# A change to a kernel

A Trainium2 kernel in raw Bass. Each change is traced through the code before it is run; then its result is given, and at the end why.

## The inputs

From the reference program:

~~~python
kernel_name = 'mk_gnn_ffn_d1_gnn_r32_b0f516'
~~~

The reference program's inputs, by name, type and shape:

~~~text
x: float32 [3125, 256]
src: int32 [53125]
dst: int32 [53125]
L0_gnn_Wq: float32 [256, 256]
L0_gnn_bq: float32 [256]
L0_gnn_Wk: float32 [256, 256]
L0_gnn_bk: float32 [256]
L0_gnn_Wv: float32 [256, 256]
L0_gnn_bv: float32 [256]
L0_gnn_Wskip: float32 [256, 256]
L0_gnn_bskip: float32 [256]
L0_gnn_ln1_g: float32 [256]
L0_gnn_ln1_b: float32 [256]
L0_gnn_W1: float32 [256, 1024]
L0_gnn_b1: float32 [1024]
L0_gnn_W2: float32 [1024, 256]
L0_gnn_b2: float32 [256]
L0_gnn_ln2_g: float32 [256]
L0_gnn_ln2_b: float32 [256]
L0_ffn_Wr: float32 [256, 8]
L0_ffn_br: float32 [8]
L0_ffn_W1: float32 [8, 256, 256]
L0_ffn_b1: float32 [8, 256]
L0_ffn_g1: float32 [8, 256]
L0_ffn_be1: float32 [8, 256]
L0_ffn_m1: float32 [8, 256]
L0_ffn_v1: float32 [8, 256]
L0_ffn_W2: float32 [8, 256, 256]
L0_ffn_b2: float32 [8, 256]
L0_ffn_g2: float32 [8, 256]
L0_ffn_be2: float32 [8, 256]
L0_ffn_m2: float32 [8, 256]
L0_ffn_v2: float32 [8, 256]
L0_ffn_Wo: float32 [8, 256, 256]
L0_ffn_bo: float32 [8, 256]
~~~

## The kernel

This version passes the check below. Parts that the changes do not touch are left out, as marked.

~~~python
from contextlib import ExitStack
import concourse.bass as bass
from concourse import mybir
F32 = mybir.dt.float32
BF16 = mybir.dt.bfloat16
I32 = mybir.dt.int32
ALU = mybir.AluOpType
ACT = mybir.ActivationFunctionType
AX = mybir.AxisListType
P = 128
N, HID, E = 3125, 256, 53125
H, D = 4, 64
# ... lines 13 to 34 stand in the diff
HALF = 313
HALVES = [(0, HALF), (HALF, GN)]
NE = 8
# ... lines 38 to 42 left out
def project(nc, ctx, io, keep):
    c = ExitStack()
    with c:
        def sb(name, shape, dt=F32):
            return c.enter_context(nc.sbuf_tensor(name, shape, dt))
        def pb(name, shape):
            return c.enter_context(nc.psum_tensor(name, shape, F32))
        def sem(name):
            return ctx.enter_context(nc.semaphore(name))
# ... lines 52 to 57 left out
        mv = sb("mv", [BP, NB, 2])
# ... lines 59 to 63 left out
        q32 = sb("q32", [BP, 2, HID])
        r32 = sb("r32", [BP, 2, HID])
# ... lines 66 to 96 stand in the diff
        psT = [pb(f"psT{b}", [P, 512]) for b in range(2)]
# ... lines 98 to 104 stand in the diff
        s_tab, s_tabpe = sem("s_tab"), sem("s_tabpe")
        s_st, s_mv, s_ve, s_rs = sem("s_st"), sem("s_mv"), sem("s_ve"), sem("s_rs")
# ... lines 107 to 109 left out
        ident, iotaF, iotaP, one = keep["ident"], keep["iotaF"], keep["iotaP"], keep["one"]
        ones = keep["ones"]
        q3 = keep["q3"]
        x_v = io["x"].rearrange("(t p) d -> p t d", p=BP)
        kv_v = io["kv"].rearrange("(t p) d -> p t d", p=BP)
        res_v = io["res"].rearrange("(t p) d -> p t d", p=BP)
# ... lines 116 to 132 stand in the diff
                    sp.dma_start(pint[0:TP, g, :], lasts[g * TP - 1:(g + 1) * TP - 1, :]).then_inc(s_ed, 16)
            sp.dma_start(xs[:, :, :], x_v).then_inc(s_x, 16)
# ... lines 135 to 141 left out
            sp.dma_start(rec_v, rec[:, :, :]).then_inc(s_rec, 16)
# ... lines 143 to 145 left out
                sp.dma_start(res_v[:, t, :], resst[:, b, :]).then_inc(s_reso[b], 16)
            with sp.Fori(0, NB - 1, 2) as t:
# ... lines 148 to 154 stand in the diff
                sp.wait_ge(s_kvo[b], 16 * ((NB + 1 - b) // 2))
                sp.wait_ge(s_reso[b], 16 * ((NB + 1 - b) // 2))
        @block.gpsimd
        def _(pool):
# ... lines 159 to 165 stand in the diff
            nc.gpsimd.iota(iof[:, :], pattern=[[1, P]], base=0, channel_multiplier=0).then_inc(s_iota, 1)
            nc.gpsimd.memset(mh[:, :], -0.5).then_inc(s_pad, 1)
            nc.gpsimd.memset(kvst[:, :, HID:VO], 0.0).then_inc(s_pad, 1)
            pool.wait_ge(s_pad, 1)
            pool.wait_ge(s_mv, NB)
            nc.gpsimd.tensor_scalar(ve[:, :], mv[:, :, 1], LN_EPS, None, ALU.add).then_inc(s_ve, 1)
# ... lines 172 to 192 left out
        def _(act):
            def part(t, b):
# ... lines 195 to 215 left out
        @block.tensor
        def _(pe):
# ... lines 218 to 229 stand in the diff
                for k in range(KC):
                    last = nc.tensor.transpose(psT[b][:, k * BP:(k + 1) * BP], xn[:, b, k * P:(k + 1) * P],
                                               ident[0:BP, 0:BP])
                last.then_inc(s_tr, 1)
            def products(t, b, fresh):
# ... lines 235 to 237 left out
                for w, ps in ((wqk, psW[b][0]), (wvs, psW[b][1])):
                    for k in range(KC):
                        last = nc.tensor.matmul(ps[0:BP, :], xnT[:, b, k, :], w[:, k, :], start=(k == 0), stop=(k == KC - 1))
# ... lines 241 to 250 left out
                products(t + 1, 1, False)
            products(NB - 1, 0, False)
# ... lines 253 to 265 stand in the diff
            dve.wait_ge(s_iota, 5)
            nc.vector.tensor_copy(iotaP[:, :], iop[:, :]).then_inc(s_const, 1)
            nc.vector.tensor_copy(iotaF[:, :], iof[:, :]).then_inc(s_const, 1)
# ... lines 269 to 298 stand in the diff
            dve.wait_ge(s_x, 16)
            with dve.Fori(0, NB) as t:
# ... lines 301 to 336 left out
                norm(t + 3, 1)
            rows(NB - 3, 0, False)
            norm(NB - 1, 0)
            rows(NB - 2, 1, False)
            rows(NB - 1, 0, False)
# ... lines 342 to 371 stand in the diff
NV = 20
(T_IN, T_TAIL, T_CARRY, T_HEAD, T_IV, T_OUT, T_FAC) = range(1, 8)
NT = 7
def attend(nc, ctx, io, keep):
    c = ExitStack()
    with c:
        def sb(name, shape, dt=F32):
            return c.enter_context(nc.sbuf_tensor(name, shape, dt))
        def pb(name, shape):
            return c.enter_context(nc.psum_tensor(name, shape, F32))
        def sem(name):
            return ctx.enter_context(nc.semaphore(name))
# ... lines 384 to 397 stand in the diff
        nrow = sb("nrow", [R, P + 1])
        F1 = sb("F1", [R, P])
        F2 = sb("F2", [R, P])
        B1 = sb("B1", [R, P])
        Gm = sb("Gm", [R, P])
# ... lines 403 to 406 left out
        carry = sb("carry", [1, H, W + 1])
        back = sb("back", [1, H, W + 1])
        iv = sb("iv", [1, H, W])
        inh = sb("inh", [1, H, W])
        fd = sb("fd", [1, H])
# ... lines 412 to 425 stand in the diff
        s_mv, s_mp = sem("s_maxv"), sem("s_maxp")
        s_nrow, s_exp, s_fx = sem("s_nrow"), sem("s_exp"), sem("s_fx")
# ... lines 428 to 443 stand in the diff
                if not fresh:
                    sp.wait_ge(s_qe, CP * cc - CP)
                    held(sp, s_turn[0])
                    sp.wait_ge(s_noh, cc - 1)
# ... lines 448 to 455 left out
            sp.wait_ge(s_qe, CP * (C - 1))
            sp.wait_ge(s_noh, C - 1)
            sp.dma_start(ohT[0][:, :], drel_row[0:W * P].partition_broadcast(BP)).then_inc(s_bc[0], 16)
        @block.gpsimd
        def _(pool):
# ... lines 461 to 467 stand in the diff
                        pool.wait_ge(s_alpha, CP * cc - CP)
                        held(pool, s_turn[1])
                        pool.wait_ge(s_mp, NT * (cc - 2) + T_IN)
                        held(pool, s_turn[1])
                    nc.gpsimd.tensor_copy(idx[:, par, :], keep["srcI"][:, bass.ds(W * cc, W)]).then_inc(s_idx, 1)
                    nc.gpsimd.tensor_copy(stc[:, par, :, :], keep["startN"][:, bass.ds(W * cc, W)].unsqueeze(1)
                                          .broadcast_to([P, H, W])).then_inc(s_idx, 1)
# ... lines 475 to 484 stand in the diff
                    ).then_inc(s_kv[j], 16)
            walk(pool, at)
# ... lines 487 to 493 stand in the diff
                if not (fresh and j < CP):
                    if jj == 0 and not (isinstance(m, int) and m >= C):
                        act.wait_ge(s_mp, NT * m + T_IN)
                        nc.scalar.activation(nrow[:, 0:P], psM[0:R, P:2 * P], ACT.Copy).then_inc(s_nrow, 1)
                    if jj == 3 and not (isinstance(m, int) and m >= C):
                        act.wait_ge(s_mv, NV * m + V_DIFF)
                        out = kv[:, W * mpar:W * mpar + W, 0:H * HW_].rearrange("p w (h e) -> p h w e", h=H)[:, :, :, D]
                        nc.scalar.activation(out, dif[:, :, :], ACT.Exp, scale=SCALE).then_inc(s_exp, 1)
# ... lines 502 to 513 stand in the diff
                last.then_inc(s_pv, 1)
            walk(act, at)
# ... lines 516 to 574 stand in the diff
            nc.vector.memset(acc[:, 12:NB, :], 0.0).then_inc(s_set, 1)
            nc.vector.memset(nrow[:, P:P + 1], 0.0).then_inc(s_set, 1)
            nc.vector.memset(tails[:, :, :], NEG).then_inc(s_set, 1)
            nc.vector.memset(heads[:, :, :], NEG).then_inc(s_set, 1)
            dve.wait_ge(s_set, 5)
            def build(half, cc, par):
                dve.wait_ge(s_bc[par], 16 * half + 16)
                nc.vector.tensor_scalar(ohT[par][:, :], ohT[par][:, :], iotaP[0:BP, 0:1], None, ALU.is_equal).then_inc(s_oht, 1)
                dve.wait_ge(s_oht, cc + 1)
# ... lines 584 to 601 stand in the diff
                if staged and jj == 1:
                    dve.wait_ge(s_mp, mp + T_TAIL)
                    nc.vector.tensor_copy(tails[:, :, 1:W + 1], psR[0:1, 0:R].rearrange("p (h w) -> p h w", h=H)).then_inc(s_mv, 1)
                    seen(V_TAIL)
# ... lines 606 to 611 left out
                if staged and jj == 2:
# ... lines 613 to 626 left out
                    nc.vector.tensor_scalar(oh0[:, :], iotaF[0:1, 0:BP], dstR[0:1, bass.ds(W * m, 1)], None,
                                            ALU.is_equal).then_inc(s_mv, 1)
                if staged and jj == 3:
                    dve.wait_ge(s_mp, mp + T_OUT)
                    nc.vector.tensor_tensor(dif[:, :, :], alm[:, :, :], psM[:, 256:256 + R].rearrange("p (h w) -> p h w", h=H),
# ... lines 632 to 643 stand in the diff
                    nc.vector.tensor_tensor_scan(out=F1[:, :], data0=nrow[:, 0:P], data1=psM[0:R, 0:P], initial=NEG,
                                                 op0=ALU.add, op1=ALU.max).then_inc(s_mv, 1)
                if staged and jj == 1:
                    dve.wait_ge(s_mp, mp + T_CARRY)
                    nc.vector.tensor_copy(cin[:, :], psR[0:R, 128:129]).then_inc(s_mv, 1)
# ... lines 649 to 654 left out
                if staged and jj == 2:
                    dve.wait_ge(s_mp, mp + T_IV)
                    nc.vector.tensor_copy(bin_[:, :], psR[0:R, 384:385]).then_inc(s_mv, 1)
                    seen(V_BIN)
                    nc.vector.tensor_tensor_scan(out=Gm[:, ::-1], data0=nrow[:, 1:P + 1][:, ::-1], data1=F2[:, ::-1],
# ... lines 660 to 700 stand in the diff
    c = ExitStack()
    with c:
        def sb(name, shape, dt=F32):
            return c.enter_context(nc.sbuf_tensor(name, shape, dt))
        def pb(name, shape):
            return c.enter_context(nc.psum_tensor(name, shape, F32))
        def sem(name):
            return ctx.enter_context(nc.semaphore(name))
        ident, acc, x1, mv3 = keep["ident"], keep["acc"], keep["x1"], keep["mv3"]
# ... lines 710 to 719 left out
        rec = sb("recden", [BP, NB, H])
# ... lines 721 to 729 left out
        mv = sb("mv1", [BP, GU, 2])
# ... lines 731 to 736 left out
        psT = [pb(f"psT2{b}", [P, 512]) for b in range(2)]
# ... lines 738 to 933 left out
def experts(nc, ctx, io, keep):
    c = ExitStack()
    with c:
        def sb(name, shape, dt=F32):
            return c.enter_context(nc.sbuf_tensor(name, shape, dt))
        def pb(name, shape):
            return c.enter_context(nc.psum_tensor(name, shape, F32))
        def sem(name):
            return ctx.enter_context(nc.semaphore(name))
        ident, x1, mv3 = keep["ident"], keep["x1"], keep["mv3"]
# ... lines 944 to 967 left out
        psT = [pb(f"psT3{b}", [P, 512]) for b in range(2)]
# ... lines 969 to 1035 left out
        def _(pe):
# ... lines 1037 to 1070 left out
            def third(g, e):
                q = jobs.index((2, e))
                pe.wait_ge(s_r, JF * NJ * g + JF * q + JF)
                for u in range(GU):
                    n = GU * (e + 1) + u
                    pe.wait_ge(s_cb, IT * g + n - 1)
                    for k in range(KC):
                        last = nc.tensor.matmul(psO[n % 2][0:BP, 0:HID], h2[:, e % 2, k, u * BP:(u + 1) * BP],
                                                we[2][:, e, k, :], start=(k == 0), stop=(k == KC - 1))
                    last.then_inc(s_l3, 1)
            def group(g, fresh, last_group):
                for q, (layer, e) in enumerate(jobs):
# ... lines 1083 to 1086 left out
                    for n, (m, a, b) in enumerate(parts):
                        if q or not fresh:
                            pe.wait_ge(s_r, JF * NJ * g + JF * (q - 1) + n + 1)
                        for k in range(KC):
                            x = xT[:, k, a:b] if layer == 1 else h1[:, e % 2, k, a:b]
                            last = nc.tensor.matmul(psF[n][:, 0:b - a], we[layer - 1][:, e, k, m * P:(m + 1) * P], x,
# ... lines 1093 to 1107 left out
            for k in range(4):
                last = nc.tensor.transpose(psO[0][:, k * NP:(k + 1) * NP], sc[:, k, :], ident[0:NP, 0:NP])
# ... lines 1110 to 1116 left out
        def _(dve):
            dve.wait_ge(s_rs, 1)
            def normal(g, fresh):
                if not fresh:
                    dve.wait_ge(s_tr, GU * g)
                for u in range(GU):
                    row = x1[:, bass.ds(GU * g + u, 1), :].rearrange("p t d -> p (t d)")
                    last = nc.vector.tensor_scalar(xg[:, u, :], row,
# ... lines 1125 to 1147 left out
            def sums(g, fresh):
                if not fresh:
                    dve.wait_ge(s_out, 16 * g)
                for n in range(IT):
                    u, e = n % GU, n // GU - 1
                    dve.wait_ge(s_l3, IT * g + n + 1)
                    ps = psO[n % 2][0:BP, 0:HID]
# ... lines 1155 to 1184 left out
            sums(G - 1, False)
def build(nc, io):
# ... lines 1187 to 1194 stand in the diff
            keep[name] = stack.enter_context(nc.sbuf_tensor("k_" + name, shape, dt))
        sb(ctx, "ident", [P, P])
        sb(ctx, "iotaF", [P, P])
        sb(ctx, "iotaP", [P, 1])
        sb(ctx, "one", [1, 1])
        sb(ctx, "ones", [P, 1])
        sb(ctx, "acc", [BP, NB, H * HW_])
# ... lines 1202 to 1210 stand in the diff
            project(nc, ctx, io, keep)
            attend(nc, ctx, io, keep)
        with ExitStack() as dense:
            sb(dense, "x1", [BP, NB, HID])
            sb(dense, "mv3", [BP, NB, 2])
            keep["we"] = [dense.enter_context(nc.sbuf_tensor(f"k_we{l}", [P, NE, KC, HID], F32)) for l in range(3)]
# ... lines 1217 to 1227 left out
    arrays, io = {}, {}
# ... lines 1229 to 1231 left out
        io[name] = nc.dram_tensor(f"in_{name}", a.shape, _mybir.dt.from_np(a.dtype), kind="ExternalInput").ap()
# ... lines 1233 to 1236 left out
~~~

## The check

Each version is built for the chip and then run in the instruction-level simulator with its race detector on. The run must end, and the outputs must be finite and agree with the reference within bounds. A version can fail by a data race, a semaphore race, a deadlock, NaN or inf, wrong values, a read of memory that it has not written, or a refusal by the build. The simulator fills memory that was never written with NaN and refuses most reads of bytes that still belong to an earlier tile.

## Change 1, to the kernel above

~~~diff
--- before.py
+++ after.py
@@ -13,22 +13,25 @@
 FF = 4 * HID
 NB, BP = 25, 125
 KC = HID // P
-TILES = (E + P - 1) // P
-TG, TP = 4, TILES // 4
-STEPS = TILES + NB - 1
-SG, SP_ = 4, STEPS // 4
-W = 20
-C = STEPS // W
-PAIRS = STEPS // 2
-CP = W // 2
-SLOT_PAIRS = 2 * CP
+LT = 2
+TL = LT * P
+TILES = (E + TL - 1) // TL
+TG, TP = 2, TILES // 2
+CP = 9
+C = 26
+STEPS = C * CP
+SG, SP_ = 2, STEPS // 2
+NBX = NB + 1
+W = LT * CP
+RING = 2 * CP
 R = H * W
 KVW = HID + H + HID
 VO = HID + H
 HW_ = D + 1
 NEG = -1.0e30
 FAR = 8192.0
-LAG = 15
+LAG = CP + 5
+NPS = 3
 GU = 5
 G = NB // GU
 GN = GU * BP
@@ -66,31 +69,33 @@
         kvst = sb("kvst", [BP, 2, KVW])
         resst = sb("resst", [BP, 2, HID])
         rest = sb("rest", [BP, 2, HID])
-        dint = sb("dint", [TP, TG, P], I32)
-        sint = sb("sint", [TP, TG, P], I32)
+        dint = sb("dint", [TP, TG, TL], I32)
+        sint = sb("sint", [TP, TG, TL], I32)
         pint = sb("pint", [TP, TG, 1], I32)
         pf = sb("pf", [TP, TG, 1])
-        ne = sb("ne", [TP, TG, P])
-        rec = sb("rec", [TP, TG, 3 * P])
-        io25 = sb("io25", [TP, NB], I32)
-        io25f = sb("io25f", [TP, NB])
-        before = sb("before", [TP, TG, NB])
-        ioS = sb("ioS", [NB, STEPS], I32)
-        ioSf = sb("ioSf", [NB, STEPS])
+        ne = sb("ne", [TP, TG, TL])
+        rec = sb("rec", [TP, TG, 3 * TL])
+        io25 = sb("io25", [TP, NBX], I32)
+        io25f = sb("io25f", [TP, NBX])
+        before = sb("before", [TP, TG, NBX])
+        ioS = sb("ioS", [NBX, STEPS], I32)
+        ioSf = sb("ioSf", [NBX, STEPS])
         ioG = sb("ioG", [SP_, SG], I32)
         ioGf = sb("ioGf", [SP_, SG])
-        first = sb("first", [NB, 1])
-        begun = sb("begun", [NB, STEPS])
+        first = sb("first", [NBX, 1])
+        begun = sb("begun", [NBX, STEPS])
+        tid = sb("tid", [SP_, SG])
         bs = sb("bs", [SP_, SG])
         bm = sb("bm", [SP_, SG])
         tidx = sb("tidx", [SP_, SG], I32)
-        grec = sb("grec", [SP_, SG, 3 * P])
-        drel = sb("drel", [SP_, SG, P])
-        drelb = sb("drelb", [SP_, SG, P], BF16)
-        mins = sb("mins", [SP_, 3, SG])
-        n0row = sb("n0row", [1, STEPS + 1])
-        v1 = sb("v1", [P, STEPS])
-        v2 = sb("v2", [P, STEPS])
+        grec = sb("grec", [SP_, SG, 3 * TL])
+        drel = sb("drel", [SP_, SG, TL])
+        drelb = sb("drelb", [SP_, SG, TL], BF16)
+        mins = sb("mins", [SP_, 3, LT, SG])
+        n0row = sb("n0row", [1, LT * STEPS + 1])
+        pbrow = sb("pbrow", [1, LT * STEPS])
+        v1 = sb("v1", [P, LT * STEPS])
+        v2 = sb("v2", [P, LT * STEPS])
         iop = sb("iop", [P, 1], I32)
         iof = sb("iof", [P, P], I32)
         psW = [[pb(f"psW{b}{k}", [P, 512]) for k in range(2)] for b in range(2)]
@@ -98,7 +103,7 @@
         psX = [pb(f"psX{b}", [P, 512]) for b in range(2)]
         s_x, s_w, s_b = sem("s_x"), sem("s_w"), sem("s_b")
         s_ed, s_rec, s_grec = sem("s_ed"), sem("s_rec"), sem("s_grec")
-        s_drel = sem("s_drel")
+        s_drel, s_tid = sem("s_drel"), sem("s_tid")
         s_kvo = [sem("s_kvo0"), sem("s_kvo1")]
         s_reso = [sem("s_reso0"), sem("s_reso1")]
         s_init, s_iota, s_const = sem("s_init"), sem("s_iota"), sem("s_const")
@@ -116,17 +121,17 @@
         rec_v = io["rec"].rearrange("(g p) d -> p g d", p=TP)
         drel_v = io["drel"].rearrange("(g p) d -> p g d", p=SP_)
         dst, src = io["dst"], io["src"]
-        FULL = 3 * TP * P
-        LAST = (TILES - 1) * P
+        FULL = TP * TL
+        LAST = (TILES - 1) * TL
         block = c.enter_context(nc.Block())
         @block.sync
         def _(sp):
             sp.wait_ge(s_init, 3)
             for t, a in ((dint, dst), (sint, src)):
-                sp.dma_start(t[:, 0:3, :], a[0:FULL].rearrange("(g p l) -> p g l", g=3, p=TP)).then_inc(s_ed, 16)
-                sp.dma_start(t[0:TP - 1, 3, :], a[FULL:LAST].rearrange("(p l) -> p l", l=P)).then_inc(s_ed, 16)
-                sp.dma_start(t[TP - 1:TP, 3, 0:E - LAST], a[LAST:E].rearrange("(p l) -> p l", p=1)).then_inc(s_ed, 16)
-            lasts = dst[0:LAST].rearrange("(t l) -> t l", l=P)[:, P - 1:P]
+                sp.dma_start(t[:, 0, :], a[0:FULL].rearrange("(p l) -> p l", l=TL)).then_inc(s_ed, 16)
+                sp.dma_start(t[0:TP - 1, 1, :], a[FULL:LAST].rearrange("(p l) -> p l", l=TL)).then_inc(s_ed, 16)
+                sp.dma_start(t[TP - 1:TP, 1, 0:E - LAST], a[LAST:E].rearrange("(p l) -> p l", p=1)).then_inc(s_ed, 16)
+            lasts = dst[0:LAST].rearrange("(t l) -> t l", l=TL)[:, TL - 1:TL]
             with nc.allow_non_contiguous_dma(reason="one word per edge tile"):
                 sp.dma_start(pint[1:TP, 0, :], lasts[0:TP - 1, :]).then_inc(s_ed, 16)
                 for g in range(1, TG):
@@ -148,7 +153,7 @@
                 store(t, 0)
                 store(t + 1, 1)
             store(NB - 1, 0)
-            sp.wait_ge(s_tab, 21)
+            sp.wait_ge(s_tab, 18)
             sp.dma_start(drel_v, drelb[:, :, :]).then_inc(s_drel, 16)
             sp.wait_ge(s_drel, 16)
             for b in range(2):
@@ -159,7 +164,7 @@
             nc.gpsimd.memset(dint[:, :, :], int(FAR)).then_inc(s_init, 1)
             nc.gpsimd.memset(sint[:, :, :], 0).then_inc(s_init, 1)
             nc.gpsimd.memset(pint[:, :, :], -1).then_inc(s_init, 1)
-            nc.gpsimd.iota(io25[:, :], pattern=[[BP, NB]], base=0, channel_multiplier=0).then_inc(s_iota, 1)
+            nc.gpsimd.iota(io25[:, :], pattern=[[BP, NBX]], base=0, channel_multiplier=0).then_inc(s_iota, 1)
             nc.gpsimd.iota(ioS[:, :], pattern=[[1, STEPS]], base=0, channel_multiplier=0).then_inc(s_iota, 1)
             nc.gpsimd.iota(ioG[:, :], pattern=[[SP_, SG]], base=0, channel_multiplier=1).then_inc(s_iota, 1)
             nc.gpsimd.iota(iop[:, :], pattern=[[0, 1]], base=0, channel_multiplier=1).then_inc(s_iota, 1)
@@ -218,12 +223,12 @@
             pe.wait_ge(s_const, 4)
             pe.wait_ge(s_tab, 7)
             for g in range(TG):
-                last = nc.tensor.matmul(psX[0][0:NB, 0:1], before[:, g, :], ones[0:TP, 0:1], start=(g == 0), stop=(g == TG - 1))
+                last = nc.tensor.matmul(psX[0][0:NBX, 0:1], before[:, g, :], ones[0:TP, 0:1], start=(g == 0), stop=(g == TG - 1))
             last.then_inc(s_tabpe, 1)
             pe.wait_ge(s_tab, 9)
             for g in range(SG):
-                nc.tensor.matmul(psX[1][0:SP_, g:g + 1], begun[:, g * SP_:(g + 1) * SP_], ones[0:NB, 0:1], start=True, stop=True)
-            nc.tensor.matmul(psX[0][0:1, 0:STEPS], ones[0:NB, 0:1], begun[:, :], start=True, stop=True).then_inc(s_tabpe, 1)
+                nc.tensor.matmul(psX[1][0:SP_, g:g + 1], begun[:, g * SP_:(g + 1) * SP_], ones[0:NBX, 0:1], start=True, stop=True)
+            nc.tensor.matmul(psX[0][0:1, 0:STEPS], ones[0:NBX, 0:1], begun[:, :], start=True, stop=True).then_inc(s_tabpe, 1)
             pe.wait_ge(s_w, 64)
             def rows(t, b):
                 pe.wait_ge(s_xn, t + 1)
@@ -253,13 +258,17 @@
             pe.wait_ge(s_tab, 24)
             pe.wait_ge(s_row, NB)
             for k, ps in ((0, psW[0][0]), (1, psW[0][1]), (2, psW[1][0])):
-                for g in range(SG):
-                    a = drel[:, g, :] if k == 1 else grec[:, g, k * P:(k + 1) * P]
-                    nc.tensor.transpose(ps[:, g * SP_:(g + 1) * SP_], a, ident[0:SP_, 0:SP_])
+                for l in range(LT):
+                    for g in range(SG):
+                        a = drel[:, g, l * P:(l + 1) * P] if k == 1 else grec[:, g, k * TL + l * P:k * TL + (l + 1) * P]
+                        at = l * STEPS + g * SP_
+                        nc.tensor.transpose(ps[:, at:at + SP_], a, ident[0:SP_, 0:SP_])
             for k, ps in ((0, psT[0]), (1, psT[1]), (2, psW[1][1])):
-                for g in range(SG):
-                    last = nc.tensor.matmul(ps[0:1, g * SP_:(g + 1) * SP_], mins[:, k, g:g + 1], ident[0:SP_, 0:SP_],
-                                            start=True, stop=True)
+                for l in range(LT):
+                    for g in range(SG):
+                        at = l * STEPS + g * SP_
+                        last = nc.tensor.matmul(ps[0:1, at:at + SP_], mins[:, k, l, g:g + 1], ident[0:SP_, 0:SP_],
+                                                start=True, stop=True)
             last.then_inc(s_tabpe, 1)
         @block.vector
         def _(dve):
@@ -269,30 +278,32 @@
             nc.vector.memset(ones[:, :], 1.0).then_inc(s_const, 1)
             dve.wait_ge(s_const, 3)
             nc.vector.tensor_scalar(ident[:, :], iotaF[:, :], iotaP[:, 0:1], None, ALU.is_equal).then_inc(s_const, 1)
-            dve.wait_ge(s_ed, 160)
-            nc.vector.tensor_copy(rec[:, :, 0:P], sint[:, :, :]).then_inc(s_tab, 1)
-            nc.vector.tensor_copy(rec[:, :, P:2 * P], dint[:, :, :]).then_inc(s_tab, 1)
+            dve.wait_ge(s_ed, 128)
+            nc.vector.tensor_copy(rec[:, :, 0:TL], sint[:, :, :]).then_inc(s_tab, 1)
+            nc.vector.tensor_copy(rec[:, :, TL:2 * TL], dint[:, :, :]).then_inc(s_tab, 1)
             nc.vector.tensor_copy(pf[:, :, :], pint[:, :, :]).then_inc(s_tab, 1)
             dve.wait_ge(s_tab, 3)
-            nc.vector.tensor_tensor(ne[:, :, 1:P], rec[:, :, P + 1:2 * P], rec[:, :, P:2 * P - 1], ALU.not_equal).then_inc(s_tab, 1)
-            nc.vector.tensor_tensor(ne[:, :, 0:1], rec[:, :, P:P + 1], pf[:, :, :], ALU.not_equal).then_inc(s_tab, 1)
+            nc.vector.tensor_tensor(ne[:, :, 1:TL], rec[:, :, TL + 1:2 * TL], rec[:, :, TL:2 * TL - 1], ALU.not_equal).then_inc(s_tab, 1)
+            nc.vector.tensor_tensor(ne[:, :, 0:1], rec[:, :, TL:TL + 1], pf[:, :, :], ALU.not_equal).then_inc(s_tab, 1)
             dve.wait_ge(s_tab, 5)
-            nc.vector.tensor_scalar(rec[:, :, 2 * P:3 * P], ne[:, :, :], NEG, None, ALU.mult).then_inc(s_tab, 1)
+            nc.vector.tensor_scalar(rec[:, :, 2 * TL:3 * TL], ne[:, :, :], NEG, None, ALU.mult).then_inc(s_tab, 1)
             nc.vector.tensor_copy(io25f[:, :], io25[:, :]).then_inc(s_const, 1)
             nc.vector.tensor_copy(ioSf[:, :], ioS[:, :]).then_inc(s_const, 1)
             nc.vector.tensor_copy(ioGf[:, :], ioG[:, :]).then_inc(s_const, 1)
             dve.wait_ge(s_const, 7)
-            nc.vector.tensor_tensor(before[:, :, :], io25f[:, :].unsqueeze(1).broadcast_to([TP, TG, NB]),
-                                    rec[:, :, 2 * P - 1:2 * P].broadcast_to([TP, TG, NB]), ALU.is_gt).then_inc(s_tab, 1)
+            nc.vector.tensor_tensor(before[:, :, :], io25f[:, :].unsqueeze(1).broadcast_to([TP, TG, NBX]),
+                                    rec[:, :, 2 * TL - 1:2 * TL].broadcast_to([TP, TG, NBX]), ALU.is_gt).then_inc(s_tab, 1)
             dve.wait_ge(s_tabpe, 1)
-            nc.vector.tensor_tensor(first[:, :], psX[0][0:NB, 0:1], iotaP[0:NB, :], ALU.add).then_inc(s_tab, 1)
+            nc.vector.tensor_tensor(first[:, :], psX[0][0:NBX, 0:1], iotaP[0:NBX, :], ALU.add).then_inc(s_tab, 1)
             dve.wait_ge(s_tab, 8)
             nc.vector.tensor_scalar(begun[:, :], ioSf[:, :], first[:, 0:1], None, ALU.is_ge).then_inc(s_tab, 1)
             dve.wait_ge(s_tabpe, 2)
             nc.vector.tensor_scalar(bs[:, :], psX[1][0:SP_, 0:SG], -1.0, None, ALU.add).then_inc(s_tab, 1)
-            nc.vector.tensor_scalar(keep["brow"][:, :], psX[0][0:1, 0:STEPS], -1.0, None, ALU.add).then_inc(s_tab, 1)
+            nc.vector.tensor_scalar(keep["brow"][:, :], psX[0][0:1, 0:STEPS], -1.0, NB - 1.0, ALU.add, ALU.min).then_inc(s_tab, 1)
             dve.wait_ge(s_tab, 11)
-            nc.vector.tensor_tensor(tidx[:, :], ioGf[:, :], bs[:, :], ALU.subtract).then_inc(s_tab, 1)
+            nc.vector.tensor_tensor(tid[:, :], ioGf[:, :], bs[:, :], ALU.subtract).then_inc(s_tid, 1)
+            dve.wait_ge(s_tid, 1)
+            nc.vector.tensor_scalar(tidx[:, :], tid[:, :], TILES - 1.0, None, ALU.min).then_inc(s_tab, 1)
             nc.vector.tensor_scalar(bm[:, :], bs[:, :], -float(BP), None, ALU.mult).then_inc(s_tab, 1)
             nc.vector.memset(n0row[:, :], NEG).then_inc(s_tab, 1)
             nc.vector.memset(one[:, :], 1.0).then_inc(s_tab, 1)
@@ -342,30 +353,37 @@
             dve.wait_ge(s_grec, 64)
             dve.wait_ge(s_tab, 15)
             for g in range(SG):
-                nc.vector.tensor_scalar(drel[:, g, :], grec[:, g, P:2 * P], bm[:, g:g + 1], None, ALU.add).then_inc(s_tab, 1)
-            dve.wait_ge(s_tab, 19)
-            nc.vector.tensor_copy(drelb[:, 0:2, :], drel[:, 0:2, :]).then_inc(s_tab, 1)
-            nc.vector.tensor_copy(drelb[:, 2:4, :], drel[:, 2:4, :]).then_inc(s_tab, 1)
-            nc.vector.tensor_reduce(mins[:, 0, :], grec[:, :, 2 * P:3 * P], AX.X, ALU.min).then_inc(s_tab, 1)
-            nc.vector.tensor_reduce(mins[:, 1, :], grec[:, :, 2 * P + 1:3 * P], AX.X, ALU.min).then_inc(s_tab, 1)
-            nc.vector.tensor_copy(mins[:, 2, :], grec[:, :, 2 * P]).then_inc(s_tab, 1)
+                nc.vector.tensor_scalar(drel[:, g, :], grec[:, g, TL:2 * TL], bm[:, g:g + 1], None, ALU.add).then_inc(s_tab, 1)
+            dve.wait_ge(s_tab, 17)
+            nc.vector.tensor_copy(drelb[:, :, :], drel[:, :, :]).then_inc(s_tab, 1)
+            for l in range(LT):
+                at = 2 * TL + l * P
+                nc.vector.tensor_reduce(mins[:, 0, l, :], grec[:, :, at:at + P], AX.X, ALU.min).then_inc(s_tab, 1)
+                nc.vector.tensor_reduce(mins[:, 1, l, :], grec[:, :, at + 1:at + P], AX.X, ALU.min).then_inc(s_tab, 1)
+                nc.vector.tensor_copy(mins[:, 2, l, :], grec[:, :, at]).then_inc(s_tab, 1)
             nc.vector.memset(keep["fwd"][:, :, :, :], NEG).then_inc(s_tab, 1)
             nc.vector.memset(keep["bwd"][:, :, :, :], NEG).then_inc(s_tab, 1)
             dve.wait_ge(s_tabpe, 3)
-            nc.vector.tensor_copy(keep["srcI"][:, :], psW[0][0][:, 0:STEPS])
-            nc.vector.tensor_copy(keep["dstR"][:, :], psW[0][1][:, 0:STEPS])
-            nc.vector.tensor_copy(keep["startN"][:, :], psW[1][0][:, 0:STEPS])
-            nc.vector.tensor_scalar(v1[:, :], psW[0][1][:, 0:STEPS], 0.0, NEG, ALU.is_lt, ALU.mult).then_inc(s_tab, 1)
-            nc.vector.tensor_scalar(v2[:, :], psW[0][1][:, 0:STEPS], BP - 1.0, NEG, ALU.is_gt, ALU.mult).then_inc(s_tab, 1)
-            nc.vector.tensor_copy(n0row[:, 0:STEPS], psW[1][1][0:1, 0:STEPS]).then_inc(s_tab, 1)
-            dve.wait_ge(s_tab, 29)
+            def by_step(row):
+                return row.rearrange("p (s l) -> p l s", l=LT)
+            def as_made(ps, n):
+                return ps[0:n, 0:LT * STEPS].rearrange("p (l s) -> p l s", l=LT)
+            nc.vector.tensor_copy(by_step(keep["srcI"][:, :]), as_made(psW[0][0], P))
+            nc.vector.tensor_copy(by_step(keep["dstR"][:, :]), as_made(psW[0][1], P))
+            nc.vector.tensor_copy(by_step(keep["startN"][:, :]), as_made(psW[1][0], P))
+            nc.vector.tensor_scalar(by_step(v1[:, :]), as_made(psW[0][1], P), 0.0, NEG, ALU.is_lt, ALU.mult).then_inc(s_tab, 1)
+            nc.vector.tensor_scalar(by_step(v2[:, :]), as_made(psW[0][1], P), BP - 1.0, NEG, ALU.is_gt, ALU.mult).then_inc(s_tab, 1)
+            nc.vector.tensor_copy(by_step(n0row[:, 0:LT * STEPS]), as_made(psW[1][1], 1)).then_inc(s_tab, 1)
+            nc.vector.tensor_copy(by_step(pbrow[:, :]), as_made(psT[1], 1)).then_inc(s_tab, 1)
+            dve.wait_ge(s_tab, 30)
             nc.vector.tensor_tensor(keep["valN"][:, :], v1[:, :], v2[:, :], ALU.add)
-            nxt = n0row[:, 1:STEPS + 1].rearrange("p (c w) -> p c w", w=W)
+            nxt = n0row[:, 1:LT * STEPS + 1].rearrange("p (c w) -> p c w", w=W)
+            pasts = pbrow[:, :].rearrange("p (c w) -> p c w", w=W)
             for h in range(H):
-                nc.vector.tensor_copy(keep["fwd"][:, :, h, 1:W + 1], psT[0][0:1, 0:STEPS].rearrange("p (c w) -> p c w", w=W))
-                nc.vector.tensor_tensor(keep["bwd"][:, :, h, 1:W + 1],
-                                        psT[1][0:1, 0:STEPS].rearrange("p (c w) -> p c w", w=W)[:, :, ::-1],
-                                        nxt[:, :, ::-1], ALU.add)
+                for l in range(LT):
+                    nc.vector.tensor_copy(keep["fwd"][:, :, h, 1 + l:W + 1:LT],
+                                          psT[0][0:1, l * STEPS:(l + 1) * STEPS].rearrange("p (c j) -> p c j", c=C))
+                nc.vector.tensor_tensor(keep["bwd"][:, :, h, 1:W + 1], pasts[:, :, ::-1], nxt[:, :, ::-1], ALU.add)
                 nc.vector.tensor_copy(keep["nxt"][:, :, h, :], nxt)
 (V_ALPHA, V_F1, V_TAIL, V_CARRY, V_INH, V_CIN, V_F2, V_B1, V_HEAD, V_BACK, V_IV, V_FD, V_FMIN, V_NEXT, V_OH0, V_BIN, V_G,
  V_DIFF, V_FAC, V_RESC) = range(1, 21)
@@ -384,14 +402,14 @@
         ident, iotaF, iotaP, one = keep["ident"], keep["iotaF"], keep["iotaP"], keep["one"]
         q3, acc, brow = keep["q3"], keep["acc"], keep["brow"]
         dstR, valN = keep["dstR"], keep["valN"]
-        kv = sb("kvring", [P, 2 * SLOT_PAIRS, KVW])
+        kv = sb("kvring", [P, LT * RING, KVW])
         idx = sb("idx", [P, 2, W], I32)
         stc = sb("stc", [P, 2, H, W])
         ohT = [sb(f"ohT{b}", [BP, W * P], BF16) for b in range(2)]
         noh = sb("noh", [BP, 2])
-        oh = sb("oh", [P, 2, 2, BP])
+        oh = sb("oh", [P, NPS, LT, BP])
         oh0 = sb("oh0", [1, BP])
-        prod = sb("prod", [P, 2, 2 * HID])
+        prod = sb("prod", [P, 2, LT * HID])
         alpha = sb("alpha", [P, 2, H, W])
         alm = sb("alm", [P, H, W])
         dif = sb("dif", [P, H, W])
@@ -412,14 +430,14 @@
         fm = sb("fm", [1, H])
         fx = sb("fx", [1, H])
         fac = sb("fac", [BP, H])
-        psQ = [pb(f"psQ{b}", [P, 512]) for b in range(2)]
-        psA = [[pb(f"psA{b}{k}", [P, 512]) for k in range(2)] for b in range(2)]
+        psQ = [pb(f"psQ{b}", [P, 512]) for b in range(NPS)]
+        psA = [pb(f"psA{b}", [P, 512]) for b in range(NPS)]
         psM = pb("psM", [P, 512])
         psR = pb("psR", [P, 512])
         s_set = sem("s_set")
         s_turn = [sem("s_turn_sp"), sem("s_turn_pool")]
         s_idx = sem("s_idx")
-        s_kv = [sem(f"s_kv{k}") for k in range(SLOT_PAIRS)]
+        s_kv = [sem(f"s_kv{k}") for k in range(RING)]
         s_bc = [sem("s_bc0"), sem("s_bc1")]
         s_oht, s_noh = sem("s_oht"), sem("s_noh")
         s_qe, s_prod, s_alpha = sem("s_qe"), sem("s_prod"), sem("s_alpha")
@@ -428,16 +446,16 @@
         s_pv, s_oh, s_agg, s_acc = sem("s_pv"), sem("s_oh"), sem("s_agg"), sem("s_acc")
         drel_row = io["drel"].rearrange("s l -> (s l)")
         block = c.enter_context(nc.Block())
-        def walk(eng, at):
-            for j in range(SLOT_PAIRS):
+        def walk(eng, at, more=0):
+            for j in range(RING):
                 at(0, j, True)
-            with eng.Fori(1, PAIRS // SLOT_PAIRS) as i:
-                for j in range(SLOT_PAIRS):
+            with eng.Fori(1, STEPS // RING) as i:
+                for j in range(RING):
                     at(i, j, False)
-            for j in range(LAG + 1):
-                at(PAIRS // SLOT_PAIRS, j, False)
+            for j in range(LAG + 1 + more):
+                at(STEPS // RING, j, False)
         def scored(i):
-            return not (isinstance(i, int) and i >= PAIRS // SLOT_PAIRS)
+            return not (isinstance(i, int) and i >= STEPS // RING)
         @block.sync
         def _(sp):
             def fetch(cc, par, fresh):
@@ -461,7 +479,7 @@
             def at(i, j, fresh):
                 if not scored(i):
                     return
-                pair = SLOT_PAIRS * i + j
+                step = RING * i + j
                 cc, par = 2 * i + j // CP, j // CP
                 if j % CP == 0:
                     if not fresh:
@@ -475,10 +493,10 @@
                     pool.wait_ge(s_idx, 2 * cc + 2)
                     held(pool, s_turn[1])
                 if not fresh:
-                    pool.wait_ge(s_agg, pair - SLOT_PAIRS + 1)
+                    pool.wait_ge(s_agg, step - RING + 1)
                     held(pool, s_turn[1])
-                for k in range(2):
-                    slot = 2 * j + k
+                for k in range(LT):
+                    slot = LT * j + k
                     nc.gpsimd.indirect_dma_start(
                         out=kv[:, slot, :], out_offset=None, in_=io["kv"],
                         in_offset=bass.IndirectOffsetOnAxis(ap=idx[:, par, (slot % W):(slot % W) + 1], axis=0)
@@ -487,7 +505,6 @@
         @block.scalar
         def _(act):
             def at(i, j, fresh):
-                pair = SLOT_PAIRS * i + j
                 m = 2 * i + j // CP - 1
                 mpar = (j // CP + 1) % 2
                 jj = j % CP
@@ -502,12 +519,11 @@
                         nc.scalar.activation(fx[:, :], fm[:, :], ACT.Exp, scale=SCALE).then_inc(s_fx, 1)
                 if fresh and j < LAG or not fresh and isinstance(i, int) and j >= LAG:
                     return
-                b = pair - LAG
-                sj = (j - LAG) % SLOT_PAIRS
+                sj = (j - LAG) % RING
                 bc = 2 * i + (j - LAG) // CP
                 act.wait_ge(s_exp, bc + 1)
-                for k in range(2):
-                    s = 2 * sj + k
+                for k in range(LT):
+                    s = LT * sj + k
                     for h in range(H):
                         last = nc.scalar.activation(kv[:, s, h * HW_:h * HW_ + D], kv[:, s, VO + h * D:VO + (h + 1) * D],
                                                     ACT.Copy, scale=kv[:, s, h * HW_ + D:(h + 1) * HW_])
@@ -516,59 +532,70 @@
         @block.tensor
         def _(pe):
             pe.wait_ge(s_set, 5)
-            def at(i, j, fresh):
-                pair = SLOT_PAIRS * i + j
-                cc, par, jj = 2 * i + j // CP, j // CP, j % CP
-                m = cc - 1
-                mpar = (par + 1) % 2
+            def expand(i, j, fresh):
+                step, cc, par, jj = RING * i + j, 2 * i + j // CP, j // CP, j % CP
+                if jj == 0:
+                    pe.wait_ge(s_oht, cc + 1)
+                if not (fresh and j < NPS):
+                    pe.wait_ge(s_prod, step - NPS + 1)
+                blk = nc.tensor.value_load(brow[0:1, bass.ds(step, 1)], min_val=0, max_val=NB - 1)
+                for k in range(LT):
+                    w = LT * jj + k
+                    for part in range(3):
+                        last = nc.tensor.matmul(psQ[j % NPS][:, k * HID:(k + 1) * HID], ohT[par][:, w * P:(w + 1) * P],
+                                                q3[:, part, bass.ds(blk, 1), :].rearrange("p a d -> p (a d)"),
+                                                start=(part == 0), stop=(part == 2))
+                last.then_inc(s_qe, 1)
+            def rest(i, j, fresh):
+                m = 2 * i + j // CP - 1
+                jj = j % CP
+                mpar = (j // CP + 1) % 2
                 staged = not (fresh and j < CP) and not (isinstance(m, int) and m >= C)
-                if scored(i):
-                    pe.wait_ge(s_oht, cc + 1)
-                    if not (fresh and j < 2):
-                        pe.wait_ge(s_prod, pair - 1)
-                    for k in range(2):
-                        blk = nc.tensor.value_load(brow[0:1, bass.ds(2 * pair + k, 1)], min_val=0, max_val=NB - 1)
-                        w = 2 * jj + k
-                        for part in range(3):
-                            last = nc.tensor.matmul(psQ[j % 2][:, k * HID:(k + 1) * HID], ohT[par][:, w * P:(w + 1) * P],
-                                                    q3[:, part, bass.ds(blk, 1), :].rearrange("p a d -> p (a d)"),
-                                                    start=(part == 0), stop=(part == 2))
-                    last.then_inc(s_qe, 1)
                 if staged and jj == 0:
                     pe.wait_ge(s_mv, NV * m + V_ALPHA)
                     pe.wait_ge(s_idx, 2 * m + 2)
                     nc.tensor.transpose(psM[0:R, 0:P], alm[:, :, :].rearrange("p h w -> p (h w)"), ident[:, :])
                     nc.tensor.transpose(psM[0:R, P:2 * P], stc[:, mpar, :, :].rearrange("p h w -> p (h w)"),
                                         ident[:, :]).then_inc(s_mp, 1)
-                    pe.wait_ge(s_mv, NV * m + V_F1)
-                    nc.tensor.matmul(psR[0:1, 0:R], F1[:, P - 1:P], ident[0:R, 0:R], start=True, stop=True).then_inc(s_mp, 1)
                 if staged and jj == 1:
                     pe.wait_ge(s_mv, NV * m + V_INH)
-                    nc.tensor.matmul(psR[0:R, 128:129], inh[:, :, :].rearrange("p h w -> p (h w)"), one[0:1, 0:1], start=True, stop=True).then_inc(s_mp, 1)
-                    pe.wait_ge(s_mv, NV * m + V_B1)
-                    nc.tensor.matmul(psR[0:1, 256:256 + R], B1[:, 0:1], ident[0:R, 0:R], start=True, stop=True).then_inc(s_mp, 1)
+                    nc.tensor.matmul(psR[0:R, 128:129], inh[:, :, :].rearrange("p h w -> p (h w)"), one[0:1, 0:1],
+                                     start=True, stop=True).then_inc(s_mp, 1)
                 if staged and jj == 2:
                     pe.wait_ge(s_mv, NV * m + V_IV)
                     nc.tensor.matmul(psR[0:R, 384:385], iv[:, :, :].rearrange("p h w -> p (h w)"), one[0:1, 0:1],
                                      start=True, stop=True).then_inc(s_mp, 1)
-                    pe.wait_ge(s_mv, NV * m + V_G)
-                    nc.tensor.transpose(psM[:, 256:256 + R], Gm[:, :], ident[0:R, 0:R]).then_inc(s_mp, 1)
                 if staged and jj == 4:
                     pe.wait_ge(s_fx, m + 1)
                     nc.tensor.matmul(psM[0:BP, 400:400 + H], oh0[:, :], fx[:, :], start=True, stop=True).then_inc(s_mp, 1)
-                if fresh and j < LAG or not fresh and isinstance(i, int) and j >= LAG:
-                    return
-                b = pair - LAG
-                sj = (j - LAG) % SLOT_PAIRS
-                pe.wait_ge(s_pv, b + 1)
-                pe.wait_ge(s_oh, b + 1)
-                if not (fresh and j < LAG + 2):
-                    pe.wait_ge(s_acc, 2 * b - 2)
-                for k in range(2):
-                    last = nc.tensor.matmul(psA[sj % 2][k][0:BP, 0:H * HW_], oh[:, sj % 2, k, :], kv[:, 2 * sj + k, 0:H * HW_],
-                                            start=True, stop=True)
-                last.then_inc(s_agg, 1)
-            walk(pe, at)
+                if not (fresh and j < LAG) and not (not fresh and isinstance(i, int) and j >= LAG):
+                    b = RING * i + j - LAG
+                    sj = (j - LAG) % RING
+                    pe.wait_ge(s_pv, b + 1)
+                    pe.wait_ge(s_oh, b + 1)
+                    if not (fresh and j < LAG + NPS):
+                        pe.wait_ge(s_acc, b - NPS + 1)
+                    for k in range(LT):
+                        last = nc.tensor.matmul(psA[sj % NPS][0:BP, 0:H * HW_], oh[:, sj % NPS, k, :],
+                                                kv[:, LT * sj + k, 0:H * HW_], start=(k == 0), stop=(k == LT - 1))
+                    last.then_inc(s_agg, 1)
+                if staged and jj == 0:
+                    pe.wait_ge(s_mv, NV * m + V_F1)
+                    nc.tensor.matmul(psR[0:1, 0:R], F1[:, P - 1:P], ident[0:R, 0:R], start=True, stop=True).then_inc(s_mp, 1)
+                if staged and jj == 1:
+                    pe.wait_ge(s_mv, NV * m + V_B1)
+                    nc.tensor.matmul(psR[0:1, 256:256 + R], B1[:, 0:1], ident[0:R, 0:R], start=True, stop=True).then_inc(s_mp, 1)
+                if staged and jj == 2:
+                    pe.wait_ge(s_mv, NV * m + V_G)
+                    nc.tensor.transpose(psM[:, 256:256 + R], Gm[:, :], ident[0:R, 0:R]).then_inc(s_mp, 1)
+            def at(i, j, fresh):
+                if scored(i):
+                    expand(i, j, fresh)
+                if j > 0:
+                    rest(i, j - 1, fresh)
+                elif not fresh:
+                    rest(i - 1, RING - 1, False)
+            walk(pe, at, more=1)
         @block.vector
         def _(dve):
             nc.vector.memset(acc[:, 0:12, :], 0.0).then_inc(s_set, 1)
@@ -584,18 +611,18 @@
                 nc.vector.tensor_scalar(noh[:, par:par + 1], ohT[par][:, 0:1], -1.0, 1.0, ALU.mult, ALU.add).then_inc(s_noh, 1)
             build(0, 0, 0)
             def at(i, j, fresh):
-                pair = SLOT_PAIRS * i + j
+                step = RING * i + j
                 cc, par, jj = 2 * i + j // CP, j // CP, j % CP
                 m = cc - 1
                 mpar = (par + 1) % 2
                 mv = NV * m
                 mp = NT * m
                 staged = not (fresh and j < CP) and not (isinstance(m, int) and m >= C)
-                def seen(step):
-                    dve.wait_ge(s_mv, mv + step)
+                def seen(n):
+                    dve.wait_ge(s_mv, mv + n)
                 if staged and jj == 0:
                     dve.wait_ge(s_alpha, CP * m + CP)
-                    if not (fresh and j < 2 * CP):
+                    if not fresh:
                         seen(0)
                     nc.vector.tensor_tensor(alm[:, :, :], alpha[:, mpar, :, :],
                                             valN[:, bass.ds(W * m, W)].unsqueeze(1).broadcast_to([P, H, W]), ALU.add).then_inc(s_mv, 1)
@@ -632,12 +659,20 @@
                                             ALU.subtract).then_inc(s_mv, 1)
                 if scored(i):
                     dve.wait_ge(s_kv[j], 32 * i + 32)
-                    dve.wait_ge(s_qe, pair + 1)
+                    dve.wait_ge(s_qe, step + 1)
                     if not (fresh and j < 2):
-                        dve.wait_ge(s_alpha, pair - 1)
-                    nc.vector.tensor_tensor(prod[:, j % 2, :].rearrange("p (k d) -> p k d", k=2),
-                                            psQ[j % 2][:, :].rearrange("p (k d) -> p k d", k=2),
-                                            kv[:, 2 * j:2 * j + 2, 0:HID], ALU.mult).then_inc(s_prod, 1)
+                        dve.wait_ge(s_alpha, step - 1)
+                    nc.vector.tensor_tensor(prod[:, j % 2, :].rearrange("p (k d) -> p k d", k=LT),
+                                            psQ[j % NPS][:, :].rearrange("p (k d) -> p k d", k=LT),
+                                            kv[:, LT * j:LT * j + LT, 0:HID], ALU.mult).then_inc(s_prod, 1)
+                if not (fresh and j < LAG - 1) and not (not fresh and isinstance(i, int) and j >= LAG - 1):
+                    b = step - LAG + 1
+                    sj = (j - LAG + 1) % RING
+                    if not (fresh and j < LAG - 1 + NPS):
+                        dve.wait_ge(s_agg, b - NPS + 1)
+                    nc.vector.tensor_tensor(oh[:, sj % NPS, :, :], iotaF[:, 0:BP].unsqueeze(1).broadcast_to([P, LT, BP]),
+                                            dstR[:, bass.ds(LT * b, LT)].unsqueeze(2).broadcast_to([P, LT, BP]),
+                                            ALU.is_equal).then_inc(s_oh, 1)
                 if staged and jj == 0:
                     dve.wait_ge(s_mp, mp + T_IN)
                     dve.wait_ge(s_nrow, m + 1)
@@ -660,41 +695,30 @@
                                                  initial=bin_[:, 0:1], op0=ALU.add, op1=ALU.max).then_inc(s_mv, 1)
                 if jj == CP - 2 and scored(i):
                     build(i + par, cc + 1, 1 - par)
-                if not (fresh and j < LAG) and not (not fresh and isinstance(i, int) and j >= LAG):
-                    b = pair - LAG
-                    sj = (j - LAG) % SLOT_PAIRS
-                    if not (fresh and j < LAG + 2):
-                        dve.wait_ge(s_agg, b - 1)
-                    nc.vector.tensor_tensor(oh[:, sj % 2, :, :], iotaF[:, 0:BP].unsqueeze(1).broadcast_to([P, 2, BP]),
-                                            dstR[:, bass.ds(2 * b, 2)].unsqueeze(2).broadcast_to([P, 2, BP]),
-                                            ALU.is_equal).then_inc(s_oh, 1)
                 if staged and jj == 6:
                     seen(V_RESC)
                 if not (fresh and j < LAG + 1):
-                    b = pair - LAG - 1
-                    sj = (j - LAG - 1) % SLOT_PAIRS
+                    b = step - LAG - 1
+                    sj = (j - LAG - 1) % RING
                     dve.wait_ge(s_agg, b + 1)
+                    blk = nc.vector.value_load(brow[0:1, bass.ds(b, 1)], min_val=0, max_val=NB - 1)
                     if not (fresh and j < LAG + 2):
-                        dve.wait_ge(s_acc, 2 * b)
-                    for k in range(2):
-                        blk = nc.vector.value_load(brow[0:1, bass.ds(2 * b + k, 1)], min_val=0, max_val=NB - 1)
-                        if k == 1:
-                            dve.wait_ge(s_acc, 2 * b + 1)
-                        row = acc[:, bass.ds(blk, 1), :].rearrange("p a d -> p (a d)")
-                        nc.vector.tensor_tensor(row, row, psA[sj % 2][k][0:BP, 0:H * HW_], ALU.add).then_inc(s_acc, 1)
+                        dve.wait_ge(s_acc, b)
+                    row = acc[:, bass.ds(blk, 1), :].rearrange("p a d -> p (a d)")
+                    nc.vector.tensor_tensor(row, row, psA[sj % NPS][0:BP, 0:H * HW_], ALU.add).then_inc(s_acc, 1)
                 if staged and jj == 5:
                     dve.wait_ge(s_mp, mp + T_FAC)
                     nc.vector.tensor_scalar(fac[:, :], psM[0:BP, 400:400 + H], noh[:, mpar:mpar + 1], None, ALU.add).then_inc(s_mv, 1)
-                    blk = nc.vector.value_load(brow[0:1, bass.ds(W * m, 1)], min_val=0, max_val=NB - 1)
+                    blk = nc.vector.value_load(brow[0:1, bass.ds(CP * m, 1)], min_val=0, max_val=NB - 1)
                     seen(V_FAC)
                     if not (fresh and j < LAG + 1):
-                        dve.wait_ge(s_acc, 2 * (pair - LAG))
+                        dve.wait_ge(s_acc, step - LAG)
                     row = acc[:, bass.ds(blk, 1), :].rearrange("p a (h e) -> p (a h) e", h=H)
                     nc.vector.tensor_tensor(row, row, fac[:, :].unsqueeze(2).broadcast_to([BP, H, HW_]), ALU.mult).then_inc(s_mv, 1)
                 if scored(i):
-                    dve.wait_ge(s_prod, pair + 1)
-                    nc.vector.tensor_reduce(alpha[:, par, :, 2 * jj:2 * jj + 2].rearrange("p h w -> p w h"),
-                                            prod[:, j % 2, :].rearrange("p (k h d) -> p k h d", k=2, h=H), AX.X, ALU.add
+                    dve.wait_ge(s_prod, step + 1)
+                    nc.vector.tensor_reduce(alpha[:, par, :, LT * jj:LT * jj + LT].rearrange("p h w -> p w h"),
+                                            prod[:, j % 2, :].rearrange("p (k h d) -> p k h d", k=LT, h=H), AX.X, ALU.add
                                             ).then_inc(s_alpha, 1)
             walk(dve, at)
 def mlp(nc, ctx, io, keep):
@@ -1187,8 +1211,8 @@
     io = dict(io)
     io["kv"] = nc.dram_tensor("kv_rows", [N, KVW], F32, kind="Internal").ap()
     io["res"] = nc.dram_tensor("residual", [N, HID], F32, kind="Internal").ap()
-    io["rec"] = nc.dram_tensor("tile_records", [TILES, 3 * P], F32, kind="Internal").ap()
-    io["drel"] = nc.dram_tensor("step_destinations", [STEPS, P], BF16, kind="Internal").ap()
+    io["rec"] = nc.dram_tensor("tile_records", [TILES, 3 * TL], F32, kind="Internal").ap()
+    io["drel"] = nc.dram_tensor("step_destinations", [STEPS, TL], BF16, kind="Internal").ap()
     with ExitStack() as ctx:
         keep = {}
         def sb(stack, name, shape, dt=F32):
@@ -1202,9 +1226,9 @@
         with ExitStack() as graph:
             sb(graph, "q3", [BP, 3, NB, HID], BF16)
             sb(graph, "brow", [1, STEPS], I32)
-            sb(graph, "srcI", [P, STEPS], I32)
+            sb(graph, "srcI", [P, LT * STEPS], I32)
             for n in ("dstR", "startN", "valN"):
-                sb(graph, n, [P, STEPS])
+                sb(graph, n, [P, LT * STEPS])
             for n in ("fwd", "bwd"):
                 sb(graph, n, [1, C, H, W + 1], BF16)
             sb(graph, "nxt", [1, C, H, W], BF16)
~~~

### Trace

1. Inventory, in diff order.
- Constants: a tile is now 256 edges in LT=2 slices. TILES=208, TP=104, CP=9, C=26, STEPS=234, SP_=117, W=18, RING=18, R=72, LAG=14, NPS=3.
- `project` buffers: resized, with `tid`, `pbrow`, NBX=26 columns and a sliced `mins` added.
- Semaphores of `project`: `s_tid` is new. Waits change to `s_ed` 128 and to `s_tab` 17, 18 and 30.
- SP loads and the `lasts` view: re-cut for TL.
- PE tables: slice loops write up to column LT*STEPS.
- DVE tables: clamps on `brow` and `tidx`, and a by-step reordering.
- `attend` buffers: a kv ring of 36 slots, three `oh` buffers, three `psQ` banks and three `psA` banks, one `s_kv` per ring place.
- `walk`: gains `more`. Pool and ACT are renamed to steps.
- PE: `at` is split into `expand` and `rest`, with `rest` one step behind.
- DVE: `oh` is built earlier, and there is one accumulation per step.
- `build`: DRAM and graph tensor shapes change.

2. Load counts. Two arrays with three DMAs each make 6. `pint` gets one DMA plus `range(1, TG)`, one more. 8*16 = 128, which `dve.wait_ge(s_ed, 128)` needs. The last tile holds 53125 - 207*256 = 133 edges, inside 256.

3. Does the step table cover everything? It needs 208+25-1 = 232 steps, and 234 exist. For block 25, `before` counts the 207 tiles whose last destination is below 3125 (the last tile ends in 8192), so `first` = 207+25 = 232. Steps 232 and 233 get bs=25, `brow` clamped to 24, and `tidx` of 207 and min(208, 207). Their `drel` is negative or 5067, so no one-hot column matches. The spare steps are harmless and in bounds.

4. `s_tab` by hand: 3 copies, 5 after `ne`, 6 `rec`, 7 `before`, 8 `first`, 9 `begun`, 11 after `bs` and `brow`, 12 `tidx`, 13 `bm`, 14 `n0row`, 15 `one`. Then two `drel` make 17, `drelb` 18, six `mins` writes 24, two memsets 26, and v1, v2, `n0row`, `pbrow` 30. The waits at 17, 18, 24 and 30 agree.

5. `tid` is written, then `dve.wait_ge(s_tid, 1)` precedes its read. `pbrow` is written before the wait for 30 and read after it. The slice `1 + l:W + 1:LT` has 9 elements for l=0 and l=1, matching j=CP.

6. The wait `dve.wait_ge(s_grec, 64)` is kept while SG falls from 4 to 2. Four gathers of 16 would have made 64; one gather per g now would make 32. The gathering lines are left out, so this stays an open suspicion of a hang.

7. PSUM in `project`: LT*STEPS = 468 fp32 columns, within 512. In `attend`, 3+3+1+1 = 8 banks, exactly the eight that PSUM has. Both `psA` matmuls of a step form one group, `start=(k == 0)`, over the same region, so the second one adds. The Trainium skill's page on PSUM says a matmul without the first flag accumulates where the bits are set, which is the case here. The kv ring shrinks from 40 to 36 slots, so its space falls.

8. Ring reuse. 18 is divisible by 3, so `j % NPS` and `sj % NPS` run continuously. `expand(step)` waits `s_prod` ≥ step-2, so product step-3 has left the bank. `rest` waits `s_acc` ≥ b-2, so accumulation b-3 is done. `oh` for b waits `s_agg` ≥ b-2, so aggregate b-3 has read it. All three are ordered while every aggregate is issued.

9. Can the lag of `rest` block a steady step? At jj=0 DVE writes `alm`, then the product, then waits T_IN. PE runs `expand(s+1)`, which needs only `s_prod` ≥ s-1, then `rest(s)` issues T_IN. The tails copy at jj=1 needs T_TAIL from the end of `rest(s-1)`, which comes after `expand(s)`. CARRY, HEAD, IV and OUT follow the same pattern. The rescale of chunk m comes at step 9m+14 and waits `s_acc` ≥ 9m, which the accumulation just before it supplies. The steady state moves.

10. First trips on PE. At i=0, j=0 only `expand` runs; j=14 runs `rest(0,13)`, without an aggregate. j=15 runs `rest(0,14)` with b=0. `rest(0,17)` is left for the next i. In the `Fori`, i=1, j=0 calls `rest(i - 1, RING - 1, False)`. Its i is a loop expression, not a Python int, so it issues b=3 and waits `s_acc` ≥ 1. That is right.

11. Last trips on PE. `eng.Fori(1, STEPS // RING)` runs i=1..12; its last body, j=17, runs `rest(12,16)` with b=218. The tail then calls `at(13, 0, False)` with a Python int. `scored` is false, j is 0, and `elif not fresh` calls `rest(12, 17, False)` with i=12, also a Python int. Does the aggregate guard accept it?

The guard is `not (not fresh and isinstance(i, int) and j >= LAG)`. Here fresh is False, 12 is an int and 17 ≥ 14, so the guard is false and the aggregate is skipped. It would have been b = 18*12+17-14 = 219. The guard was meant for i=13, where j ≥ 14 lies past the end.

12. Does another call issue b=219? `rest(13,0)` has b = 234-14 = 220, and `rest(13,13)` has b=233. `more=1` adds only `rest(13,14)`, which the guard rightly skips. Aggregates issued are 0..218 and 220..233, which is 233 increments of `s_agg`.

13. Consequence on DVE. At step 234 it accumulates b=219 and waits `s_agg` ≥ 220. Aggregate 220 satisfies it: its `oh` was made at DVE step 233 and its `s_acc` bound is 218. DVE then reads `psA[0]`, still holding step 216's sums, which is finite wrong data. A later write to that bank, for b=222, waits `s_acc` ≥ 220, so no race is added.

For k=0..13, accumulation 219+k waits for 220+k and aggregate 220+k supplies it. At step 248, b=233, `dve.wait_ge(s_agg, b + 1)` wants 234. PE has issued everything it has, and the value stays at 233.

14. Is anything earlier cut short? The Pool wait `step - RING + 1` is at most 233-17 = 216, and it comes before the gap. ACT for b up to 233 waits only for `s_exp` up to 26, supplied by chunk 25 at step 237. Neither hides nor repairs the missing increment.

15. Weighing. The missing aggregate 219 leaves DVE waiting for ever on every schedule, and the outputs are never finished, so the wrong sum is not what gets compared first. The open `s_grec` count could only bring a hang sooner. No race or refusal shows in the printed lines. The forecast is that the run never ends, with DVE held at `s_agg` ≥ 234, or earlier at `s_grec`.

Verdict before the run: it deadlocks (chance of passing: 3 in 100).

### Result

The version deadlocked.

~~~text
DeadlockException: Deadlock detected!
simulate(): machine quiescent with 5 timeline(s) still parked — deadlock:
  The program has branches, so an instruction said to be still to come may never run.
  Core 0: DVE is stuck at I-562 (EventSemaphore, just before kernel.py:356): s_grec (Sem105) is 32 and must be >= 64. Everything found on this core that adds to it has run; PL I-139 (DMACopy, kernel.py:182) is the last in program order.
  Core 0: PE is stuck at I-326 (EventSemaphore, just before kernel.py:265): s_tab (Sem115) is 15 and must be >= 24. DVE I-563 (TensorScalarPtr, kernel.py:356) would add 1, but comes 1 instruction after I-562, where DVE is stuck; 14 more instructions would add to it.
  Core 0: ACT is stuck at I-607 (EventSemaphore, just before kernel.py:514): barrier_Pool_Activation_PE_DVE_SP_release (Sem97) is 0 and must be >= 1. PL I-616 (EventSemaphore, just before kernel.py:490) would add 4, but comes 1 instruction after I-615, where PL is stuck; 3 more instructions would add to it.
  Core 0: PL is stuck at I-615 (EventSemaphore, just before kernel.py:490): barrier_Pool_Activation_PE_DVE_SP_gather (Sem96) is 1 and must be >= 4. PE I-608 (Drain, just after kernel.py:270) would add 1, but comes 26 instructions after I-326, where PE is stuck; 14 more instructions would add to it.
  Core 0: SP is stuck at I-109 (DMACopy, kernel.py:157): s_tab (Sem115) is 15 and must be >= 18. DVE I-563 (TensorScalarPtr, kernel.py:356) would add 1, but comes 1 instruction after I-562, where DVE is stuck; 14 more instructions would add to it.
~~~

## Trying a fix

Step 6 suspected this wait: DVE is stuck at I-562 because `s_grec` is 32 and `dve.wait_ge(s_grec, 64)` still counts four gathers. The four other stuck engines follow from it. Steps 11 to 13 give a second hang, the skipped aggregate 219, which is mended too.

~~~diff
--- before.py
+++ after.py
@@ -351,5 +351,5 @@
             rows(NB - 2, 1, False)
             rows(NB - 1, 0, False)
-            dve.wait_ge(s_grec, 64)
+            dve.wait_ge(s_grec, 32)
             dve.wait_ge(s_tab, 15)
             for g in range(SG):
@@ -569,5 +569,5 @@
                     pe.wait_ge(s_fx, m + 1)
                     nc.tensor.matmul(psM[0:BP, 400:400 + H], oh0[:, :], fx[:, :], start=True, stop=True).then_inc(s_mp, 1)
-                if not (fresh and j < LAG) and not (not fresh and isinstance(i, int) and j >= LAG):
+                if not (fresh and j < LAG) and not (not scored(i) and j >= LAG):
                     b = RING * i + j - LAG
                     sj = (j - LAG) % RING
~~~

The wait now asks for the 32 that arrive, all of both gathers. `scored(12)` is true, so `rest(12, 17, False)` issues b=219, while `rest(13, 14)` is still skipped; `s_agg` reaches 234. Its chunk is 24 with jj=8, so no staged matmul is added. No space is added. The risk is `attend`, which the failing run never reached: a race or wrong value there, or a stale count in a left-out line, could still show. Chance of passing: 82 in 100.

The patched version passed the check.

The message of the failing run shows that 32 is the full count at this wait, since everything found that adds to `s_grec` had run. The pass confirms that the run ends with both hunks in; the patched version was not run on a chip. The guard hunk was not run alone, so the second hang rests on the recount. The patch cures: it gives up no overlap and no part of the change. That "both gathers" make up the 32 is a reading of left-out lines.

## Why change 1 failed

The deciding rule is arithmetic: a wait above the total of all increments never ends. The Trainium skill's DMA page adds that a DMA's data has all landed only at its full 16, so a wait for every gather must equal 16 times their number. Before the change `SG` was 4 and the literal 64 agreed with it; the line `SG, SP_ = 2, STEPS // 2` took that away.

The same rule decides the aggregates. An end guard that tests only for a Python int holds while each call passes its own i and the loop's i is a loop expression. Before the change `at` did so, and the last loop body's aggregates came from the `Fori` with a loop expression. Here `rest` gets 12 from the unrolled tail.

A chip would hang too, because no further increment exists there either (not run).

The trace in hindsight. The forecast was right, but it rested mainly on a later fault. Step 6 had the reported cause and left it open because the gathering lines are left out; the message settles it. Step 15 ranked the skipped aggregate above it, though DVE never leaves `project`.

Steps 11 to 13 recount correctly: 219 + 14 = 233 increments against a need of 234. That hang was never seen in a run, as the earlier one hides it. The patched version does not have it: `not scored(i) and j >= LAG` lets i=12 through, because 12 < 13, and still stops i=13. The `s_tab` count in step 4 agrees with the 15 shown.

To carry over. When a change alters how many increments a semaphore gets, from DMAs or from compute instructions, recount every kept numeric wait on it. When work is shifted one step later in an unrolled tail, run its end guards with the shifted index.
